# A change to a kernel

A Trainium2 kernel in Tile. Each change is traced through the code before it is run; then its result is given, and at the end why.

## The inputs

From the reference program:

~~~python
kernel_name = 'mk_adj_resnorm_d4_adj_512_889e3e'
~~~

The reference program's inputs, by name, type and shape:

~~~text
x: float32 [128, 128, 512]
adj: float32 [128, 128]
L0_gnn_weight: float32 [512, 512]
L0_gnn_bias: float32 [512]
L1_gnn_Wq: float32 [512, 512]
L1_gnn_Wk: float32 [512, 512]
L1_gnn_Wv: float32 [512, 512]
L2_gnn_W: float32 [512, 512]
L2_gnn_a: float32 [1024, 1]
L2_gnn_beta: float32 [1]
L3_gnn_b: float32 [128]
~~~

## The kernel

This version passes the check below. Parts that the changes do not touch are left out, as marked.

~~~python
from contextlib import ExitStack
import concourse.bass as bass
import concourse.tile as tile
from concourse import mybir
from concourse.masks import make_identity
from concourse._compat import with_exitstack
FP = mybir.dt.float32
AF = mybir.ActivationFunctionType
ALU = mybir.AluOpType
AX = mybir.AxisListType
EPS = 1e-5
ALPHA = 0.2
class InOrder:
    def __init__(self, tc, engine):
        self.tc, self.engine = tc, engine
    def __getattr__(self, name):
        op = getattr(self.engine, name)
        return lambda *args, **kw: self.tc.keep_in_program_order(op(*args, **kw))
@with_exitstack
def kernel_body(
    ctx: ExitStack,
    tc: tile.TileContext,
# ... lines 23 to 34 left out
):
# ... lines 36 to 38 left out
    B, N, D = x.shape
    P = 128
    assert N == P and D % P == 0
    K = D // P
    Q = P // 32
    H = D // 2
    G = 4
    NG = B // G
    WARM = 8
    assert B % G == 0 and K == 4
    const = ctx.enter_context(tc.tile_pool(name="const", bufs=1))
    data = ctx.enter_context(tc.tile_pool(name="data", bufs=2))
    work = ctx.enter_context(tc.tile_pool(name="work", bufs=1))
    small = ctx.enter_context(tc.tile_pool(name="small", bufs=2))
    psum = ctx.enter_context(tc.tile_pool(name="psum", bufs=1, space=bass.MemoryType.PSUM))
    dram = ctx.enter_context(tc.tile_pool(name="dram", bufs=2, space=bass.MemoryType.DRAM))
    def bank(name):
        return psum.tile([P, D], FP, tag="ps", name=name, bufs=2)
    def on_all(row, n):
        return bass.AP(tensor=row.tensor, offset=row.offset, ap=[[0, P], [1, n]])
    adj_sb = const.tile([P, P], FP)
    nc.sync.dma_start(adj_sb, adj)
    x1, x2, x3 = {}, {}, {}
    def load(g):
        x1[g] = data.tile([P, G, D], FP, tag="x1", name=f"x1_{g}", bufs=3)
        if g == 0:
            for b in range(G):
                nc.sync.dma_start(x1[g][:, b, :], x[b])
                if b == 1:
                    nc.sync.dma_start(bias_sb, on_all(bias0, D))
        else:
            sync.dma_start(x1[g], x[g * G : (g + 1) * G].rearrange("b n d -> n b d"))
    bias_sb = const.tile([P, D], FP)
    load(0)
    w0_sb = const.tile([P, K, D], FP)
    nc.scalar.dma_start(w0_sb, w0.rearrange("(k p) f -> p k f", p=P))
    wq_sb = work.tile([P, K, D], FP, tag="tv", name="wq_sb")
    nc.sync.dma_start(wq_sb, wq.rearrange("(k p) f -> p k f", p=P))
    wk_sb = work.tile([P, K, D], FP, tag="c", name="wk_sb")
    nc.sync.dma_start(wk_sb, wk.rearrange("(k p) f -> p k f", p=P))
    wv_sb = work.tile([P, K, D], FP, tag="xB", name="wv_sb")
    nc.sync.dma_start(wv_sb, wv.rearrange("(k p) f -> p k f", p=P))
    w2_sb = const.tile([P, K, D], FP)
    nc.sync.dma_start(w2_sb, w2.rearrange("(k p) f -> p k f", p=P))
    a_sb = data.tile([P, 2, D], FP, tag="x3", name="a_sb", bufs=1)
    nc.sync.dma_start(a_sb.rearrange("p s d -> p (s d)"), on_all(a2, 2 * D))
    beta_sb = const.tile([P, 1], FP)
    nc.sync.dma_start(beta_sb, on_all(beta, 1))
    b3_sb = const.tile([P, 1], FP)
    nc.sync.dma_start(b3_sb, b3.rearrange("(p o) -> p o", o=1))
    bias_halves = {0: bias_sb[:, :H], 2: bias_sb[:, H:]}
    ident = const.tile([P, P], FP)
    make_identity(nc, ident)
    for tag, n in (("r0", 1), ("r12", 1)):
        for i in range(n):
            r = psum.tile([P, 2, H], FP, tag=tag, name=f"first_{tag}_{i}", bufs=n)
            pe.matmul(r, ident, ident[:, None, :].to_broadcast([P, G, P]), start=True, stop=True)
    mhalf = const.tile([P, G], FP)
    dve.memset(mhalf, -0.5)
    adjT = const.tile([P, P], FP)
# ... lines 99 to 106 left out
    m_qk = const.tile([P, K, D], FP)
    wvT = const.tile([P, K, D], FP)
    wa = psum.tile([P, 2, D], FP, tag="wa", name="wa")
    wa_sum = const.tile([P, 2], FP)
    beta_i = const.tile([P, P], FP)
    beta_b = beta_i[:, None, :].to_broadcast([P, G, P])
    def weight_blocks(at, key, w, tag=None, inner_at=None):
        def blk(kh, ch):
            return w[:, 2 * kh : 2 * kh + 2, H * ch : H * ch + H]
        t = {}
        def factor(i):
            if i == 0:
                home, args = (const, {}) if tag is None else (data, dict(tag=tag))
                u = home.tile([P, 3, 2, H], FP, name=f"t_{key}", **args)
                t.update({1: blk(0, 1), 2: u[:, 0], 3: u[:, 1], 4: u[:, 2]})
                bw[key] = {
                    1: blk(0, 0), 2: blk(1, 0), 3: blk(1, 1), 4: t[4], 5: t[1], 6: t[2], 7: t[3],
                }
            to, left, op, right = (
                (3, blk(1, 1), ALU.subtract, blk(0, 1)),
                (2, t[3], ALU.add, blk(0, 0)),
                (4, blk(1, 0), ALU.subtract, t[2]),
                (1, blk(0, 1), ALU.subtract, blk(0, 0)),
            )[i]
            dve.tensor_tensor(t[to], left, right, op)
        def inner(i):
            b = bw[key][i]
            quad = {(k, c): b[:, k, c * P : (c + 1) * P] for k in range(2) for c in range(2)}
            v = const.tile([P, 4, P], FP, name=f"u{i}_{key}")
            u = {2: v[:, 0], 3: v[:, 1], 4: v[:, 2], 1: v[:, 3]}
            dve.tensor_tensor(u[3], quad[1, 1], quad[0, 1], ALU.subtract)
            dve.tensor_tensor(u[2], u[3], quad[0, 0], ALU.add)
            dve.tensor_tensor(u[4], quad[1, 0], u[2], ALU.subtract)
            dve.tensor_tensor(u[1], quad[0, 1], quad[0, 0], ALU.subtract)
            bw_inner[key, i] = {
                1: quad[0, 0], 2: quad[1, 0], 3: quad[1, 1], 4: u[4], 5: u[1], 6: u[2], 7: u[3],
            }
        for i in range(4):
            emit(at[i], factor, i)
        for n, i in enumerate((2, 4)):
            if inner_at is not None:
                emit(inner_at[n], inner, i)
    bw, bw_inner = {}, {}
    def prepare_v(c):
        pv = bank(f"p_wv{c}")
        for e in range(K):
            pe.transpose(pv[:, e * P : (e + 1) * P], wv_sb[:, e, c * P : (c + 1) * P], ident)
        act.copy(wvT[:, c, :], pv)
    col = const.tile([P, 2, K], FP)
    def prepare_dots(k):
        for i in range(2):
            scr = work.tile([P, D], FP, tag="scr", name=f"scr_wa_{i}_{k}")
# ... lines 159 to 167 left out
    def prepare_rows():
        for i in range(2):
            for k in range(K):
                pe.transpose(
                    wa[:, i, k * P : (k + 1) * P],
                    col[:, i, k : k + 1].to_broadcast([P, P]),
                    ident,
                )
    pieces = []
    def emit(at, f, *args):
        pieces.append((at, lambda: f(*args)))
    def each(at, f):
        for b in range(len(at)):
            emit(at[b], f, b)
    def row(at, step, n=G):
        return [at + i * step for i in range(n)]
    TABLE = dict(
# ... lines 185 to 191 left out
        move_rel=row(41.2, 0.1), inverse=[42.5], v=row(41.302, 1, 7),
        attend=[51.22, 52.54, 54.14, 54.51],
        residual=[51.6, 52.92, 54.5, 54.9], squares1=[52.0, 53.3, 54.9, 55.3],
        dots=[51.9, 53.3, 54.95, 55.6], norm1=[56.1], scale=[57.2],
        apply1=row(65.4, 0.33),
        spread=[57.3], leaky=[61.3], weighted=[63.2], greatest=[63.7], exps=[63.75],
        divide=[64.6], turn_att=[68.6], with_beta=[69.0], turn_blocks_2=[64.95], move_2=[65.0],
        gather=[70.051, 71.478, 72.808, 74.429],
        z_sums=row(75.0, 0.5), z_inner=[76.1, 76.4, 77.2, 77.5], z_w=row(76.69, 1, 7), exp=[84.1, 84.9, 96.0, 99.2],
        elu=[85.9, 86.7, 96.85, 99.9], norm2=[101.3], apply2=row(102.3, 0.33),
        widen=[103.95, 104.32, 105.44, 106.85], top=[104.4, 104.95, 105.85, 107.25],
        norm3=[108.1], apply3=row(108.6, 0.33), store=[110.0],
    )
    EARLY = dict(
        y=row(0.5, 1), y_sums=row(4.3, 0.5), y_w=row(7, 1, 7),
        stats0=row(14.4, 0.4), norm0=[16.2], m=row(28, 1, 7), scores=row(36.5, 1),
        masked=[39.95], squares=[40.4], turn_rel=[40.3], move_rel=row(41.2, 0.1),
        v=row(42, 1, 7), attend=row(50.6, 1), residual=row(51.0, 1), squares1=row(51.4, 1),
        norm1=[55.5],
    )
    FIRST = {
        0: dict(EARLY, stats0=row(15.8, 0.02), norm0=[15.95], apply0=row(18.0, 0.1), turn=row(20.4, 0.3),
                dots=[57.8, 58.75, 59.9, 60.6], scale=[61.2], spread=[62.0], leaky=[62.3], weighted=[62.9],
                greatest=[64.0], exps=[64.05], divide=[65.05], turn_blocks_2=[65.6], move_2=[65.65]),
        1: dict(y=row(-9.5, 0.3), y_sums=row(-4.0, 0.1), y_w=row(7, 1, 7), stats0=row(14.4, 0.4), norm0=[16.2], attend=[49.7, 52.43, 53.65, 54.02], apply0=row(18.0, 0.1), turn=row(20.3, 0.3),
                x_sums=row(22.5, 0.5)),
    }
    LAST = {
        NG - 3: dict(
            exp=[0.8, 10.5, 13.0, 18.0], elu=[4.4, 12.3, 17.2, 20.9], norm2=[23.3],
            apply2=row(24.6, 0.8), squares3=row(28.0, 0.8), widen=[44.7, 54.9, 55.0, 59.3],
            top=[45.6, 58.77, 58.78, 61.05], norm3=[64.32], apply3=row(66.0, 0.8), store=[69.0],
        ),
        NG - 2: dict(
            scale=[4.2], apply1=row(4.5, 0.9), spread=[6.9], leaky=[7.4], weighted=[9.0],
            greatest=[11.5], exps=[12.2], divide=[14.6], turn_att=[18.35], with_beta=[19.6],
            gather=row(33.1, 0.9), z_sums=row(37.0, 0.05),
            z_w=[37.2, 38.9, 41.0, 42.7, 44.9, 46.6, 48.3], exp=[50.3, 51.0, 53.0, 57.0],
            elu=[51.95, 54.2, 58.8, 64.35], norm2=[66.6], apply2=row(67.9, 0.8),
            widen=[69.3, 70.2, 74.5, 77.3], top=[74.3, 74.9, 76.2, 77.7], stats3=row(75.7, 0.05),
            norm3=[75.95], apply3=row(79.0, 0.8), store=[82.0],
        ),
        NG - 1: dict(
            load_w2=[-20.0], m=[0.0, 1.73, 3.46, 5.2, 7.4, 9.1, 10.8], scores=row(12.7, 0.9), masked=[16.4],
            squares=[17.2], turn_rel=[20.3], inverse=[19.0],
            v=[16.7, 18.4, 20.6, 22.3, 24.0, 25.8, 27.5],
            attend=row(29.4, 0.86), residual=row(30.4, 0.87), stats1=row(33.9, 0.1),
            norm1=[34.3], dots=row(34.4, 0.1), scale=[42.7], apply1=row(39.0, 0.8),
            spread=[44.0], leaky=[44.1], weighted=[45.6],
            greatest=[47.0], exps=row(48.0, 0.6), divide=row(48.7, 0.6),
            turn_att=row(49.2, 0.6), with_beta=row(49.7, 0.6), gather=[50.0, 50.9, 55.2, 59.6],
            z_w=[51.8, 56.1, 60.4, 63.9], exp=[55.3, 59.6, 63.9, 67.5],
            elu=[56.5, 62.0, 67.5, 70.9], norm2=[58.75, 64.3, 69.8, 73.2],
            apply2=[60.2, 65.8, 71.3, 74.7], widen=[67.45, 68.4, 73.4, 76.0],
            stats3=[61.1, 66.65, 74.1, 76.5], norm3=[62.0, 67.45, 74.2, 76.6],
            top=[69.86, 73.25, 75.5, 77.0],
            apply3=[70.9, 74.3, 76.4, 78.0], store=[71.8, 75.2, 77.3, 78.9],
        ),
    }
    SLOT = 2.48
    LAST_M = 28.0 * (NG - 1) + 28
    def times(g):
        t = {key: [28.0 * g + v for v in at] for key, at in TABLE.items()}
        t.update({key: [28.0 * g + v for v in at] for key, at in FIRST.get(g, {}).items()})
        t.update({key: [LAST_M + v / SLOT for v in at] for key, at in LAST.get(g, {}).items()})
        return t
    ORDER = (1, 2, 6, 5, 7, 3, 4)
    REGION = {1: 0, 6: 0, 7: 0, 4: 0, 2: 1, 5: 2, 3: 2}
    BLOCK = {1: (0, 0), 2: (0, 0), 6: (0, 1), 3: (0, 1), 5: (1, 1), 7: (1, 1), 4: (1, 0)}
    def left_factors(at, s, aT, tag, name, keep, inner_at=None):
        def blk(nh, kh):
            return s[aT][:, 2 * kh : 2 * kh + 2, 2 * P * nh : 2 * P * (nh + 1)]
        def first():
            sums = work.tile([P, 3 + keep, 2, 2 * P], FP, tag=tag, name=f"s_{name}")
            s1, s2, s4 = (sums[:, i] for i in range(3))
            s3 = sums[:, 3] if keep else blk(1, 0)
            s["f"] = {1: blk(0, 0), 2: blk(0, 1), 3: s4, 4: blk(1, 1), 5: s1, 6: s2, 7: s3}
            pool.tensor_tensor(s1, blk(1, 0), blk(1, 1), ALU.add)
# ... lines 270 to 273 left out
        def inner_sums(i):
# ... lines 275 to 279 left out
            if i == 0:
                v = work.tile([P, 3 + keep, 2, P], FP, tag=tag + "i", name=f"si_{name}")
# ... lines 282 to 298 left out
    def by_rows(p, a, b, first):
        for j in range(2):
            for k in range(2):
                pe.matmul(
                    p[:, j, :],
                    a[:, k, j * P : (j + 1) * P],
                    b[:, k, :],
                    start=(first and j == 0 and k == 0),
                    stop=(j == 1 and k == 1),
                    skip_group_check=True,
                )
    def by_columns(p, a, b, first):
        for c in range(2):
            for k in range(2):
                pe.matmul(
                    p[:, c, :],
                    b[:, k, c * P : (c + 1) * P],
                    a[:, k, :],
                    start=(first and c == 0 and k == 0),
                    stop=(c == 1 and k == 1),
                    skip_group_check=True,
                )
    SMALL = (
# ... lines 322 to 325 left out
    SMALL_BANK = {1: 0, 6: 0, 7: 0, 2: 1, 5: 2, 3: 2, 4: 3}
    STEPS = {
# ... lines 328 to 331 left out
        for key in ("m", "0", "v")
# ... lines 333 to 337 left out
    def inner_product(at, which, name, mul, s, w, c):
        columns = mul is by_columns
        q = {}
        def step(n):
            if n == 0:
                q["p"] = psum.tile([P, Q, P], FP, tag="pi", name=f"pi{which}_{name}", bufs=2)
# ... lines 344 to 367 left out
    def product(at, name, mul, s, w, c, fresh, begin=None, before=None, lead=0.7, inner=False):
        r = {}
        def fill(where):
            r[where] = region(where)
            act.copy(r[where], before[where][:, None, :].to_broadcast([P, 2, H]))
        def region(where):
            tag = ("r0", "pi", "r12")[where]
            return psum.tile(
                [P, 2, H], FP, tag=tag, name=f"r{where}_{name}", bufs=2 if tag == "pi" else 1
            )
        def step(i):
            if i == 1 and begin is not None:
                begin()
            where = REGION[i]
            first = i in (1, 2, 5)
            if first and before is not None and where in before:
                first = False
            elif first:
                r[where] = region(where)
            mul(r[where], s["f"][i], bw[w][i], first)
        def out(i):
            p, dst = r[REGION[i]], c(*BLOCK[i])
            if fresh and i in (1, 6, 5, 4):
                act.copy(dst, p)
            else:
                dve.tensor_tensor(dst, p, dst, ALU.add)
        def out_inner(i):
            p = r[REGION[i]]
            for block in (1, 1), (1, 0):
                dst = c(*(block if i == 7 else BLOCK[i]))
                if fresh and REGION[i] == 0:
                    act.copy(dst, p)
                else:
                    dve.tensor_tensor(dst, p, dst, ALU.add)
                if i != 7:
                    break
# ... lines 404 to 417 left out
    def rows_of(t):
        return lambda nh, ch: t()[:, 2 * nh : 2 * nh + 2, H * ch : H * ch + H]
    def stats(s, g, b, t):
        if b == 0:
            s["mv"] = small.tile([P, G, 2], FP, tag="mv", name=f"mv_{g}", bufs=6)
        st = small.tile([P, 6], FP, tag="st", name=f"st_{g}_{b}")
        dve.bn_stats(st, t)
        dve.bn_aggr(s["mv"][:, b, :], st)
    def sums_of(s, g):
        for key in ("add", "sq"):
            s[key] = small.tile([P, G], FP, tag=f"ln_{key}", name=f"{key}_{g}")
    def square(s, g, b, x):
        scr = work.tile([P, D], FP, tag="scr3", name=f"scr3_{g}_{b}")
        act.activation(scr, x, AF.Square, accum_out=s["sq"][:, b : b + 1])
    def norm(at, apply_at, s, g, t, from_sums=False):
        n = G // len(at)
        def spread(i):
            sl = slice(i * n, i * n + n)
            ve = small.tile([P, n], FP, tag=f"ve{n}", name=f"ve_{g}_{i}")
            if from_sums:
                m = small.tile([P, G, 1], FP, tag="mean", name=f"mean_{g}")
                s["mv"] = m
                m = m[:, :, 0]
                dve.tensor_scalar(m, s["add"], 1.0 / D, None, op0=ALU.mult)
                dve.tensor_scalar(
                    s["sq"], s["sq"], 1.0 / D, EPS, op0=ALU.mult, op1=ALU.add
                )
                dve.scalar_tensor_tensor(ve, m, -1.0, m, op0=ALU.mult, op1=ALU.mult)
                dve.tensor_tensor(ve, ve, s["sq"], ALU.add)
            else:
                dve.tensor_scalar(ve, s["mv"][:, sl, 1], EPS, None, op0=ALU.add)
            s["r", i] = small.tile([P, n], FP, tag=f"rstd{n}", name=f"rstd_{g}_{i}")
            pool.tensor_tensor(s["r", i], ve, mhalf[:, sl], ALU.pow)
        def shift(i):
            sl = slice(i * n, i * n + n)
            s["nm", i] = small.tile([P, n], FP, tag=f"nmean{n}", name=f"nmean_{g}_{i}")
            dve.scalar_tensor_tensor(
                s["nm", i], s["mv"][:, sl, 0], -1.0, s["r", i], op0=ALU.mult, op1=ALU.mult
            )
        def apply(b):
            i, j = b // n, b % n
            act.activation(
                t()[:, b, :],
                t()[:, b, :],
                AF.Identity,
                bias=s["nm", i][:, j : j + 1],
                scale=s["r", i][:, j : j + 1],
            )
        each(at, spread)
        for i in range(len(at)):
            emit(apply_at[i * n] - 0.1, shift, i)
        each(apply_at, apply)
    def layer0(g, t):
        s = {}
        def aggregate(b):
            if b == 0:
                s["yT"] = work.tile([P, K, G * P], FP, tag="aT_yz", name=f"yT_{g}")
# ... lines 475 to 491 left out
        product(
# ... lines 493 to 496 left out
            "0",
            rows_of(lambda: x1[g]),
            False,
            before=bias_halves,
            lead={0: 4.4, 1: 0.2}.get(g, 0.7),
            inner=inner,
        )
        each(t["stats0"], lambda b: stats(s, f"0_{g}", b, x1[g][:, b, :]))
        norm(t["norm0"], t["apply0"], s, f"0_{g}", lambda: x1[g])
    def layer1(g, t):
        s = {}
        summed = g < NG - 1
        def turn_blocks(b):
            if b == 0:
                s["xB"] = work.tile([P, Q, K, G, P // Q], FP, tag="xB", name=f"xB_{g}")
                s["xT"] = work.tile([P, K, G * P], FP, tag="aT_x", name=f"xT_{g}")
            dve.transpose(
                s["xB"][:, :, :, b, :].rearrange("p q k u -> p k q u"),
                x1[g][:, b, :].rearrange("p (k q u) -> p k q u", k=K, q=Q),
            )
        def move(a):
            n = P // Q
            for q in range(Q):
                sync.dma_start(
                    s["xT"][q * n : (q + 1) * n].rearrange("p k (b n) -> p (k b) n", b=G)[
                        :, :, a * n : (a + 1) * n
                    ],
                    s["xB"][a * n : (a + 1) * n, q].rearrange("p k b n -> p (k b) n"),
                )
        def turn(b):
            if b == 0:
                s["xT"] = work.tile([P, K, G * P], FP, tag="aT_x", name=f"xT_{g}")
            p = bank(f"p_xT_{g}_{b}")
            for k in range(K):
                pe.transpose(
                    p[:, k * P : (k + 1) * P], x1[g][:, b, k * P : (k + 1) * P], ident
                )
            act.copy(
                s["xT"][:, :, b * P : (b + 1) * P], p.rearrange("p (k n) -> p k n", k=K)
            )
        def begin_middle():
            s["tT"] = work.tile([P, K, G * P], FP, tag="tv", name=f"tT_{g}")
        def middle_block(nh, ch):
            return s["tT"][:, 2 * ch : 2 * ch + 2, 2 * P * nh : 2 * P * (nh + 1)]
# ... lines 541 to 551 left out
        def masked():
            s["rel"] = work.tile([P, G, P], FP, tag="e", name=f"rel_{g}", bufs=2)
            dve.tensor_tensor(
                s["rel"], s["p"].rearrange("p (b n) -> p b n", b=G), adjT_b, ALU.mult
            )
        def squares():
            s["n2"] = small.tile([P, G], FP, tag="n2", name=f"n2_{g}")
            for b in range(G):
                scr = work.tile([P, D], FP, tag="scr3", name=f"scr_rel_{g}_{b}")
                act.activation(
                    scr[:, :P], s["rel"][:, b, :], AF.Square, accum_out=s["n2"][:, b : b + 1]
                )
        def turn_rel():
            s["relB"] = work.tile([P, 2, Q, 2 * P // Q], FP, tag="blocks", name=f"relB_{g}", bufs=2)
            s["relT"] = work.tile([P, 2, 2 * P], FP, tag="relT", name=f"relT_{g}")
            for b in range(G):
                dve.transpose(
                    s["relB"][:, b // 2].rearrange("p q (u j) -> p q u j", j=2)[:, :, :, b % 2],
                    s["rel"][:, b, :].rearrange("p (q u) -> p q u", q=Q),
                )
        def turn_last():
            p = bank(f"p_relT_{g}")
            for b in range(G):
                pe.transpose(p[:, b * P : (b + 1) * P], s["rel"][:, b, :], ident)
            s["relT"] = work.tile([P, 2, 2 * P], FP, tag="relT", name=f"relT_{g}")
            act.copy(
                s["relT"].rearrange("p h (n j) -> p h j n", j=2),
                p.rearrange("p (h j n) -> p h j n", h=2, j=2),
            )
        def move_rel(a):
            n = P // Q
            for q in range(Q):
                sync.dma_start(
                    s["relT"][q * n : (q + 1) * n, :, 2 * a * n : 2 * (a + 1) * n],
                    s["relB"][a * n : (a + 1) * n, :, q, :],
                )
        def inverse():
            s["rn"] = small.tile([P, G], FP, tag="rn", name=f"rn_{g}")
            pool.tensor_tensor(s["rn"], s["n2"], mhalf, ALU.pow)
        def begin_values():
            s["v"] = work.tile([P, G, D], FP, tag="tv", name=f"v_{g}")
        def attend(b):
            s["o", b] = bank(f"p_o1_{g}_{b}")
            pe.matmul(
                s["o", b],
                s["relT"][:, b // 2, :].rearrange("p (n j) -> p n j", j=2)[:, :, b % 2],
                s["v"][:, b, :],
                start=True,
                stop=True,
            )
        def residual(b):
            if b == 0:
                x2[g] = data.tile([P, G, D], FP, tag="x2", name=f"x2_{g}")
                if summed:
                    sums_of(s, f"1_{g}")
            dve.scalar_tensor_tensor(
                x2[g][:, b, :],
                s["o", b],
                s["rn"][:, b : b + 1],
                x1[g][:, b, :],
                op0=ALU.mult,
                op1=ALU.add,
                **(dict(accum_out=s["add"][:, b : b + 1]) if summed else {}),
            )
        def dots(b):
            if b == 0:
                s["d"] = small.tile([P, 2, G], FP, tag="d12", name=f"d12_{g}")
            for i in range(2):
                scr = work.tile([P, D], FP, tag="scr", name=f"scr_{g}_{b}_{i}")
                dve.scalar_tensor_tensor(
                    scr,
                    x2[g][:, b, :],
                    1.0,
                    wa[:, i, :],
                    op0=ALU.mult,
                    op1=ALU.mult,
                    accum_out=s["d"][:, i, b : b + 1],
                )
        def scale_dots():
            for i in range(2):
                dve.scalar_tensor_tensor(
                    s["d"][:, i, :],
                    s["mv"][:, :, 0],
                    wa_sum[:, i : i + 1],
                    s["d"][:, i, :],
                    op0=ALU.mult,
                    op1=ALU.add,
                )
            dve.tensor_tensor(
                s["d"], s["d"], s["r", 0][:, None, :].to_broadcast([P, 2, G]), ALU.mult
            )
            s12[g] = s["d"]
# ... lines 644 to 662 left out
        product(
            t["v"], f"v_{g}", by_rows, s, "v", rows_of(lambda: s["v"]), True, begin_values,
            inner=inner,
        )
        each(t["attend"], attend)
        each(t["residual"], residual)
        if g == NG - 1:
            each(t["stats1"], lambda b: stats(s, f"1_{g}", b, x2[g][:, b, :]))
        each(t["dots"], dots)
        emit(t["scale"][0], scale_dots)
        if summed:
            each(t["squares1"], lambda b: square(s, f"1_{g}", b, x2[g][:, b, :]))
        norm(t["norm1"], t["apply1"], s, f"1_{g}", lambda: x2[g], summed)
    s12 = {}
    def layer2(g, t):
        s = {}
        late = g >= NG - 2
        summed = g < NG - 3
        def spread():
            if late or g == 0:
                p = bank(f"p_s2_{g}")
                for b in range(G):
                    pe.transpose(
                        p[:, b * P : (b + 1) * P],
                        s12[g][:, 1, b : b + 1].to_broadcast([P, P]),
                        ident,
                    )
                s["s2"] = p.rearrange("p (b n) -> p b n", b=G)
            else:
                line = dram.tile([P, G], FP, tag="s2", name=f"s2d_{g}")
                sync.dma_start(line, s12[g][:, 1, :])
                wide = work.tile([P, P, G], FP, tag="blocks", name=f"s2_{g}", bufs=2)
                sync.dma_start(
                    wide.rearrange("p n b -> p (n b)"),
                    line.rearrange("n b -> (n b)")[None, :].to_broadcast([P, P * G]),
                )
                s["s2"] = wide.rearrange("p n b -> p b n")
        def leaky():
            e = work.tile([P, G, P], FP, tag="e", name=f"e_{g}", bufs=2)
            dve.tensor_tensor(
                e,
                s["s2"],
                s12[g][:, 0, :, None].to_broadcast([P, G, P]),
                ALU.add,
            )
            dve.scalar_tensor_tensor(e, e, ALPHA, e, op0=ALU.mult, op1=ALU.max)
            s["e"] = e
        def weighted():
            pool.tensor_tensor(s["e"], s["e"], adj_b, ALU.mult)
        def greatest():
            s["nm"] = small.tile([P, G], FP, tag="nm", name=f"nm_{g}")
            dve.tensor_reduce(s["nm"], s["e"], AX.X, ALU.max, negate=True)
        def exps(i):
            if i == 0:
                s["sums"] = small.tile([P, G], FP, tag="sums", name=f"sums_{g}")
# ... lines 718 to 725 left out
        def divide(i):
            rs = small.tile([P, n], FP, tag=f"rs{n}", name=f"rs_{g}_{i}")
# ... lines 728 to 738 left out
        def turn_att(i):
            s["p", i] = psum.tile([P, D], FP, tag="pi", name=f"p_eT_{g}_{i}", bufs=2)
            for b in range(i * n, i * n + n):
                pe.transpose(s["p", i][:, b * P : (b + 1) * P], s["e"][:, b, :], ident)
        def with_beta(i):
            if i == 0:
                s["eT"] = work.tile([P, G, P], FP, tag="eT", name=f"eT_{g}")
            dve.tensor_tensor(
                s["eT"][:, i * n : i * n + n, :],
                s["p", i].rearrange("p (b n) -> p b n", b=G)[:, i * n : i * n + n, :],
                beta_b[:, i * n : i * n + n, :],
                ALU.add,
            )
        def turn_blocks():
            s["eB"] = work.tile([P, Q, G, P // Q], FP, tag="blocks", name=f"eB_{g}", bufs=2)
            dve.transpose(
                s["eB"].rearrange("p q b u -> p b q u"),
                s["e"].rearrange("p b (q u) -> p b q u", q=Q),
            )
        def move():
            m = P // Q
            blocks = dram.tile([P, Q, G * m], FP, tag="eB", name=f"eBd_{g}")
            sync.dma_start(blocks, s["eB"].rearrange("p q b u -> p q (b u)"))
            eT = work.tile([P, Q, G, m], FP, tag="eT", name=f"eT_{g}")
# ... lines 763 to 768 left out
        def gather(b):
            if b == 0:
                s["zT"] = work.tile([P, K, G * P], FP, tag="aT_yz", name=f"zT_{g}")
# ... lines 772 to 783 left out
        def begin():
            s["c"] = work.tile([P, G, D], FP, tag="c", name=f"c_{g}")
            for b in range(G):
                s["c", b] = s["c"][:, b, :]
        def load_again():
            s["w2"] = data.tile([P, K, D], FP, tag="x1", name="w2_again", bufs=3)
            sync.dma_start(s["w2"], w2.rearrange("(k p) f -> p k f", p=P))
        def direct(b):
            tag = ("r0", "pi")[b % 2]
            s["c", b] = psum.tile([P, D], FP, tag=tag, name=f"c_{g}_{b}", bufs=1 + b % 2)
# ... lines 794 to 801 left out
        def exp(b):
            s["m", b] = work.tile([P, D], FP, tag="m", name=f"m_{g}_{b}", bufs=2)
            act.activation(s["m", b], s["c", b], AF.Exp)
        def elu(b):
            if b == 0:
                if g < NG - 2:
                    x3[g] = data.tile([P, G, D], FP, tag="x3", name=f"x3_{g}", bufs=1)
                elif g < NG - 1:
                    x3[g] = work.tile([P, G, D], FP, tag="tv", name=f"x3_{g}")
                else:
                    x3[g] = work.tile([P, G, D], FP, tag="xB", name=f"x3_{g}")
            x = x3[g][:, b, :]
            dve.scalar_tensor_tensor(
                x, s["c", b], 0.0, x2[g][:, b, :], op0=ALU.max, op1=ALU.add
            )
            if summed:
                if b == 0:
                    sums_of(s, f"2_{g}")
                dve.scalar_tensor_tensor(
                    x, s["m", b], 1.0, x, op0=ALU.min, op1=ALU.add,
                    accum_out=s["add"][:, b : b + 1],
                )
            else:
                dve.scalar_tensor_tensor(x, s["m", b], 1.0, x, op0=ALU.min, op1=ALU.add)
                stats(s, f"2_{g}", b, x)
        n = G // len(t["exps"])
        emit(t["spread"][0], spread)
        emit(t["leaky"][0], leaky)
# ... lines 830 to 832 left out
        each(t["divide"], divide)
        if late:
            each(t["turn_att"], turn_att)
            each(t["with_beta"], with_beta)
# ... lines 837 to 840 left out
        if g < NG - 1:
            left_factors(t["z_sums"], s, "zT", "s_yz", f"z_{g}", 0, None if late else t["z_inner"])
            product(
                t["z_w"], f"z_{g}", by_rows, s, "2", rows_of(lambda: s["c"]), True, begin,
                inner=not late,
            )
        else:
            emit(t["load_w2"][0], load_again)
            each(t["z_w"], direct)
        each(t["exp"], exp)
        each(t["elu"], elu)
        if summed:
            each([v + 0.7 for v in t["elu"]], lambda b: square(s, f"2_{g}", b, x3[g][:, b, :]))
        norm(t["norm2"], t["apply2"], s, f"2_{g}", lambda: x3[g], summed)
    def layer3(g, t):
        s = {}
        def widen(b):
            other = {
                (NG - 3, 1): "pi", (NG - 3, 2): "r12", (NG - 2, 0): "pi", (NG - 2, 1): "r12",
                (NG - 1, 3): "pi", (NG - 2, 3): "r12",
            }.get((g, b))
            if other is None:
                s["a", b] = bank(f"p_a_{g}_{b}")
            else:
                s["a", b] = psum.tile(
                    [P, D], FP, tag=other, name=f"p_a_{g}_{b}", bufs=2 if other == "pi" else 1
                )
            pe.matmul(s["a", b], adjT, x3[g][:, b, :], start=True, stop=True)
        def squares(b):
            if b == 0:
                for key in ("sq", "sum", "top", "r"):
                    s[key] = small.tile([P, G], FP, tag=f"l3_{key}", name=f"{key}_{g}", bufs=2)
            scr = work.tile([P, D], FP, tag="scr3", name=f"scr3_{g}_{b}")
            act.activation(scr, x3[g][:, b, :], AF.Square, accum_out=s["sq"][:, b : b + 1])
        def top(b):
            x = x3[g][:, b, :]
            mx = small.tile([P, 1], FP, tag="mx", name=f"mx_{g}_{b}")
            dve.tensor_reduce(mx, s["a", b], AX.X, ALU.max)
            tp = s["top"][:, b : b + 1]
            act.activation(tp, mx, AF.Relu, bias=b3_sb)
            act.activation(x, x, AF.Identity, bias=tp, accum_out=s["sum"][:, b : b + 1])
        def spread(i):
            sl = slice(i * n, i * n + n)
            s["mean", i] = small.tile([P, n], FP, tag=f"l3_mean{n}", name=f"mean3_{g}_{i}")
            dve.tensor_scalar(s["mean", i], s["sum"][:, sl], -1.0 / D, None, op0=ALU.mult)
            d = small.tile([P, n], FP, tag=f"l3_d{n}", name=f"d3_{g}_{i}")
            dve.tensor_tensor(d, s["mean", i], s["top"][:, sl], ALU.add)
            dve.scalar_tensor_tensor(d, d, -1.0, d, op0=ALU.mult, op1=ALU.mult)
            dve.tensor_scalar(s["sq"][:, sl], s["sq"][:, sl], 1.0 / D, EPS, op0=ALU.mult, op1=ALU.add)
            dve.tensor_tensor(d, d, s["sq"][:, sl], ALU.add)
            pool.tensor_tensor(s["r"][:, sl], d, mhalf[:, sl], ALU.pow)
        def shift(i):
            sl = slice(i * n, i * n + n)
            dve.tensor_tensor(s["mean", i], s["mean", i], s["r"][:, sl], ALU.mult)
        def apply(b):
            x = x3[g][:, b, :]
            act.activation(
                x,
                x,
                AF.Identity,
                bias=s["mean", b // n][:, b % n : b % n + 1],
                scale=s["r"][:, b : b + 1],
            )
        def store(i):
            for b in range(i * n, i * n + n):
                sync.dma_start(out[g * G + b], x3[g][:, b, :])
        def spread_early(i):
            sl = slice(i * n, i * n + n)
            ve = small.tile([P, n], FP, tag=f"ve{n}", name=f"ve3_{g}_{i}")
            dve.tensor_scalar(ve, s["mv"][:, sl, 1], EPS, None, op0=ALU.add)
            s["r", i] = small.tile([P, n], FP, tag=f"l3_r{n}", name=f"r3_{g}_{i}")
            pool.tensor_tensor(s["r", i], ve, mhalf[:, sl], ALU.pow)
        def top_late(b):
            if b == 0:
                s["top"] = small.tile([P, G], FP, tag="l3_top", name=f"top_{g}", bufs=2)
            mx = small.tile([P, 1], FP, tag="mx", name=f"mx_{g}_{b}")
            dve.tensor_reduce(mx, s["a", b], AX.X, ALU.max)
            tp = s["top"][:, b : b + 1]
            dve.tensor_scalar(tp, mx, b3_sb, 0.0, op0=ALU.add, op1=ALU.max)
        def shift_late(i):
            sl = slice(i * n, i * n + n)
            s["mean", i] = small.tile([P, n], FP, tag=f"l3_mean{n}", name=f"mean3_{g}_{i}")
            m = s["mean", i]
            dve.tensor_tensor(m, s["mv"][:, sl, 0], s["top"][:, sl], ALU.add)
            dve.tensor_tensor(m, s["top"][:, sl], m, ALU.subtract)
            dve.tensor_tensor(m, m, s["r", i], ALU.mult)
        def apply_late(b):
            x = x3[g][:, b, :]
            act.activation(
                x,
                x,
                AF.Identity,
                bias=s["mean", b // n][:, b % n : b % n + 1],
                scale=s["r", b // n][:, b % n : b % n + 1],
            )
        n = G // len(t["store"])
        each(t["widen"], widen)
        if g < NG - 2:
            squared = t.get("squares3", [v - 0.1 for v in t["widen"]])
            each(squared, squares)
            each(t["top"], top)
            each(t["norm3"], spread)
            for i in range(len(t["norm3"])):
                emit(t["apply3"][i * n] - 0.1, shift, i)
            each(t["apply3"], apply)
        else:
            each(t["stats3"], lambda b: stats(s, f"3_{g}", b, x3[g][:, b, :]))
            each(t["norm3"], spread_early)
            each(t["top"], top_late)
            for i in range(len(t["norm3"])):
                emit(t["top"][i * n + n - 1] + 0.01, shift_late, i)
            each(t["apply3"], apply_late)
        each(t["store"], store)
    emit(
        6.0,
        lambda: dve.tensor_tensor(
            bias_halves[2], bias_halves[2], bias_halves[0], ALU.subtract
        ),
    )
    weight_blocks(row(-1, 0), "0", w0_sb, inner_at=[30.0, 30.2])
    weight_blocks([11.85, 11.86, 12.85, 12.86], "k", wk_sb, tag="x2")
    qk = {"qT": wq_sb}
    left_factors(row(12.0, 0.1), qk, "qT", "s_x", "q", 1)
    product(row(14, 1, 7), "qk", by_rows, qk, "k", rows_of(lambda: m_qk), True)
    weight_blocks([19.8, 19.81, 20.9, 20.91], "m", m_qk, inner_at=[31.0, 32.0])
    each(row(21.0, 0.1), prepare_v)
    each([29.8, 30.4, 34.0, 34.5], prepare_dots)
    emit(34.9, lambda: dve.tensor_scalar(beta_i, ident, beta_sb, None, op0=ALU.mult))
    weight_blocks(row(36.0, 1.0), "v", wvT, inner_at=[39.6, 40.0])
    emit(49.0, prepare_rows)
    emit(57.76, lambda: dve.tensor_reduce(wa_sum, wa, AX.X, ALU.add, negate=True))
    weight_blocks(row(72.3, 0.1), "2", w2_sb, inner_at=[73.0, 73.1])
    for g in range(NG):
        for layer in (layer0, layer1, layer2, layer3):
            layer(g, times(g))
    for _, f in sorted(pieces, key=lambda p: p[0]):
        f()
_INS = ['x', 'adj', 'L0_gnn_weight', 'L0_gnn_bias', 'L1_gnn_Wq', 'L1_gnn_Wk', 'L1_gnn_Wv',
        'L2_gnn_W', 'L2_gnn_a', 'L2_gnn_beta', 'L3_gnn_b']
_OUTS = [((128, 128, 512), 'float32')]
def kernel(**inputs):
# ... lines 982 to 988 left out
    for name in _INS:
        a = _np.ascontiguousarray(inputs[name])
        arrays[f"in_{name}_dram"] = a
        args.append(nc.dram_tensor(f"in_{name}_dram", a.shape, _mybir.dt.from_np(a.dtype), kind="ExternalInput").ap())
    for i, (shape, dtype) in enumerate(_OUTS):
        dt = _mybir.dt.from_np(_np.dtype(dtype))
        args.append(nc.dram_tensor(f"out_{i}_dram", shape, dt, kind="ExternalOutput").ap())
# ... lines 996 to 1001 left out
~~~

## The check

Each version is built for the chip and then run in the instruction-level simulator with its race detector on. The run must end, and the outputs must be finite and agree with the reference within bounds. A version can fail by a data race, a semaphore race, a deadlock, NaN or inf, wrong values, a read of memory that it has not written, or a refusal by the build. The simulator fills memory that was never written with NaN and refuses most reads of bytes that still belong to an earlier tile. Tile gives a tile its slot at its first write; tiles of one tag take their slots in the order in which the code first writes them, while other ready work may be reordered; a deadlock over slots is found when the kernel is built.

## Change 1, to the kernel above

~~~diff
--- before.py
+++ after.py
@@ -57,35 +57,34 @@
     def on_all(row, n):
         return bass.AP(tensor=row.tensor, offset=row.offset, ap=[[0, P], [1, n]])
     adj_sb = const.tile([P, P], FP)
-    nc.sync.dma_start(adj_sb, adj)
+    sync.dma_start(adj_sb, adj)
     x1, x2, x3 = {}, {}, {}
     def load(g):
         x1[g] = data.tile([P, G, D], FP, tag="x1", name=f"x1_{g}", bufs=3)
         if g == 0:
             for b in range(G):
-                nc.sync.dma_start(x1[g][:, b, :], x[b])
-                if b == 1:
-                    nc.sync.dma_start(bias_sb, on_all(bias0, D))
+                sync.dma_start(x1[g][:, b, :], x[b])
         else:
             sync.dma_start(x1[g], x[g * G : (g + 1) * G].rearrange("b n d -> n b d"))
     bias_sb = const.tile([P, D], FP)
     load(0)
+    sync.dma_start(bias_sb, on_all(bias0, D))
     w0_sb = const.tile([P, K, D], FP)
-    nc.scalar.dma_start(w0_sb, w0.rearrange("(k p) f -> p k f", p=P))
+    sync.dma_start(w0_sb, w0.rearrange("(k p) f -> p k f", p=P))
     wq_sb = work.tile([P, K, D], FP, tag="tv", name="wq_sb")
-    nc.sync.dma_start(wq_sb, wq.rearrange("(k p) f -> p k f", p=P))
+    sync.dma_start(wq_sb, wq.rearrange("(k p) f -> p k f", p=P))
     wk_sb = work.tile([P, K, D], FP, tag="c", name="wk_sb")
-    nc.sync.dma_start(wk_sb, wk.rearrange("(k p) f -> p k f", p=P))
+    sync.dma_start(wk_sb, wk.rearrange("(k p) f -> p k f", p=P))
     wv_sb = work.tile([P, K, D], FP, tag="xB", name="wv_sb")
-    nc.sync.dma_start(wv_sb, wv.rearrange("(k p) f -> p k f", p=P))
+    sync.dma_start(wv_sb, wv.rearrange("(k p) f -> p k f", p=P))
     w2_sb = const.tile([P, K, D], FP)
-    nc.sync.dma_start(w2_sb, w2.rearrange("(k p) f -> p k f", p=P))
+    sync.dma_start(w2_sb, w2.rearrange("(k p) f -> p k f", p=P))
     a_sb = data.tile([P, 2, D], FP, tag="x3", name="a_sb", bufs=1)
-    nc.sync.dma_start(a_sb.rearrange("p s d -> p (s d)"), on_all(a2, 2 * D))
+    sync.dma_start(a_sb.rearrange("p s d -> p (s d)"), on_all(a2, 2 * D))
     beta_sb = const.tile([P, 1], FP)
-    nc.sync.dma_start(beta_sb, on_all(beta, 1))
+    sync.dma_start(beta_sb, on_all(beta, 1))
     b3_sb = const.tile([P, 1], FP)
-    nc.sync.dma_start(b3_sb, b3.rearrange("(p o) -> p o", o=1))
+    sync.dma_start(b3_sb, b3.rearrange("(p o) -> p o", o=1))
     bias_halves = {0: bias_sb[:, :H], 2: bias_sb[:, H:]}
     ident = const.tile([P, P], FP)
     make_identity(nc, ident)
@@ -198,7 +197,7 @@
         divide=[64.6], turn_att=[68.6], with_beta=[69.0], turn_blocks_2=[64.95], move_2=[65.0],
         gather=[70.051, 71.478, 72.808, 74.429],
         z_sums=row(75.0, 0.5), z_inner=[76.1, 76.4, 77.2, 77.5], z_w=row(76.69, 1, 7), exp=[84.1, 84.9, 96.0, 99.2],
-        elu=[85.9, 86.7, 96.85, 99.9], norm2=[101.3], apply2=row(102.3, 0.33),
+        elu=[85.9, 86.7, 96.85, 99.9], squares2=[86.6, 87.4, 97.55, 100.6], norm2=[101.3], apply2=row(102.3, 0.33),
         widen=[103.95, 104.32, 105.44, 106.85], top=[104.4, 104.95, 105.85, 107.25],
         norm3=[108.1], apply3=row(108.6, 0.33), store=[110.0],
     )
@@ -218,7 +217,7 @@
     }
     LAST = {
         NG - 3: dict(
-            exp=[0.8, 10.5, 13.0, 18.0], elu=[4.4, 12.3, 17.2, 20.9], norm2=[23.3],
+            exp=[0.8, 10.5, 13.0, 18.0], elu=[4.4, 12.3, 17.2, 20.9], squares2=[6.1, 14, 18.9, 22.6], norm2=[23.3],
             apply2=row(24.6, 0.8), squares3=row(28.0, 0.8), widen=[44.7, 54.9, 55.0, 59.3],
             top=[45.6, 58.77, 58.78, 61.05], norm3=[64.32], apply3=row(66.0, 0.8), store=[69.0],
         ),
@@ -227,7 +226,7 @@
             greatest=[11.5], exps=[12.2], divide=[14.6], turn_att=[18.35], with_beta=[19.6],
             gather=row(33.1, 0.9), z_sums=row(37.0, 0.05),
             z_w=[37.2, 38.9, 41.0, 42.7, 44.9, 46.6, 48.3], exp=[50.3, 51.0, 53.0, 57.0],
-            elu=[51.95, 54.2, 58.8, 64.35], norm2=[66.6], apply2=row(67.9, 0.8),
+            elu=[51.95, 54.2, 58.8, 64.35], squares2=[53.65, 55.9, 60.5, 66.05], norm2=[66.6], apply2=row(67.9, 0.8),
             widen=[69.3, 70.2, 74.5, 77.3], top=[74.3, 74.9, 76.2, 77.7], stats3=row(75.7, 0.05),
             norm3=[75.95], apply3=row(79.0, 0.8), store=[82.0],
         ),
@@ -235,13 +234,13 @@
             load_w2=[-20.0], m=[0.0, 1.73, 3.46, 5.2, 7.4, 9.1, 10.8], scores=row(12.7, 0.9), masked=[16.4],
             squares=[17.2], turn_rel=[20.3], inverse=[19.0],
             v=[16.7, 18.4, 20.6, 22.3, 24.0, 25.8, 27.5],
-            attend=row(29.4, 0.86), residual=row(30.4, 0.87), stats1=row(33.9, 0.1),
+            attend=row(29.4, 0.86), residual=row(30.4, 0.87), squares1=[31.3, 32.17, 33.04, 33.91],
             norm1=[34.3], dots=row(34.4, 0.1), scale=[42.7], apply1=row(39.0, 0.8),
             spread=[44.0], leaky=[44.1], weighted=[45.6],
             greatest=[47.0], exps=row(48.0, 0.6), divide=row(48.7, 0.6),
             turn_att=row(49.2, 0.6), with_beta=row(49.7, 0.6), gather=[50.0, 50.9, 55.2, 59.6],
             z_w=[51.8, 56.1, 60.4, 63.9], exp=[55.3, 59.6, 63.9, 67.5],
-            elu=[56.5, 62.0, 67.5, 70.9], norm2=[58.75, 64.3, 69.8, 73.2],
+            elu=[56.5, 62.0, 67.5, 70.9], squares2=[58.2, 63.7, 69.2, 72.6], norm2=[58.75, 64.3, 69.8, 73.2],
             apply2=[60.2, 65.8, 71.3, 74.7], widen=[67.45, 68.4, 73.4, 76.0],
             stats3=[61.1, 66.65, 74.1, 76.5], norm3=[62.0, 67.45, 74.2, 76.6],
             top=[69.86, 73.25, 75.5, 77.0],
@@ -428,22 +427,17 @@
             s[key] = small.tile([P, G], FP, tag=f"ln_{key}", name=f"{key}_{g}")
     def square(s, g, b, x):
         scr = work.tile([P, D], FP, tag="scr3", name=f"scr3_{g}_{b}")
-        act.activation(scr, x, AF.Square, accum_out=s["sq"][:, b : b + 1])
-    def norm(at, apply_at, s, g, t, from_sums=False):
+        act.activation(scr, x, AF.Square, scale=D**-0.5, accum_out=s["sq"][:, b : b + 1])
+    def variance(ve, add, sq):
+        dve.scalar_tensor_tensor(ve, add, -1.0 / D**2, add, op0=ALU.mult, op1=ALU.mult)
+        dve.scalar_tensor_tensor(ve, sq, EPS, ve, op0=ALU.add, op1=ALU.add)
+    def norm(at, apply_at, s, g, t, from_sums=False, sums=None):
         n = G // len(at)
         def spread(i):
             sl = slice(i * n, i * n + n)
             ve = small.tile([P, n], FP, tag=f"ve{n}", name=f"ve_{g}_{i}")
             if from_sums:
-                m = small.tile([P, G, 1], FP, tag="mean", name=f"mean_{g}")
-                s["mv"] = m
-                m = m[:, :, 0]
-                dve.tensor_scalar(m, s["add"], 1.0 / D, None, op0=ALU.mult)
-                dve.tensor_scalar(
-                    s["sq"], s["sq"], 1.0 / D, EPS, op0=ALU.mult, op1=ALU.add
-                )
-                dve.scalar_tensor_tensor(ve, m, -1.0, m, op0=ALU.mult, op1=ALU.mult)
-                dve.tensor_tensor(ve, ve, s["sq"], ALU.add)
+                variance(ve, s["add"][:, sl], s["sq"][:, sl])
             else:
                 dve.tensor_scalar(ve, s["mv"][:, sl, 1], EPS, None, op0=ALU.add)
             s["r", i] = small.tile([P, n], FP, tag=f"rstd{n}", name=f"rstd_{g}_{i}")
@@ -451,8 +445,9 @@
         def shift(i):
             sl = slice(i * n, i * n + n)
             s["nm", i] = small.tile([P, n], FP, tag=f"nmean{n}", name=f"nmean_{g}_{i}")
+            mean, scale = (s["add"][:, sl], -1.0 / D) if from_sums else (s["mv"][:, sl, 0], -1.0)
             dve.scalar_tensor_tensor(
-                s["nm", i], s["mv"][:, sl, 0], -1.0, s["r", i], op0=ALU.mult, op1=ALU.mult
+                s["nm", i], mean, scale, s["r", i], op0=ALU.mult, op1=ALU.mult
             )
         def apply(b):
             i, j = b // n, b % n
@@ -462,6 +457,7 @@
                 AF.Identity,
                 bias=s["nm", i][:, j : j + 1],
                 scale=s["r", i][:, j : j + 1],
+                **({} if sums is None else dict(accum_out=sums()["add"][:, b : b + 1])),
             )
         each(at, spread)
         for i in range(len(at)):
@@ -505,7 +501,6 @@
         norm(t["norm0"], t["apply0"], s, f"0_{g}", lambda: x1[g])
     def layer1(g, t):
         s = {}
-        summed = g < NG - 1
         def turn_blocks(b):
             if b == 0:
                 s["xB"] = work.tile([P, Q, K, G, P // Q], FP, tag="xB", name=f"xB_{g}")
@@ -557,7 +552,7 @@
         def squares():
             s["n2"] = small.tile([P, G], FP, tag="n2", name=f"n2_{g}")
             for b in range(G):
-                scr = work.tile([P, D], FP, tag="scr3", name=f"scr_rel_{g}_{b}")
+                scr = work.tile([P, D], FP, tag="scr3", name=f"sq_{g}_{b}")
                 act.activation(
                     scr[:, :P], s["rel"][:, b, :], AF.Square, accum_out=s["n2"][:, b : b + 1]
                 )
@@ -602,8 +597,7 @@
         def residual(b):
             if b == 0:
                 x2[g] = data.tile([P, G, D], FP, tag="x2", name=f"x2_{g}")
-                if summed:
-                    sums_of(s, f"1_{g}")
+                sums_of(s, f"1_{g}")
             dve.scalar_tensor_tensor(
                 x2[g][:, b, :],
                 s["o", b],
@@ -611,7 +605,7 @@
                 x1[g][:, b, :],
                 op0=ALU.mult,
                 op1=ALU.add,
-                **(dict(accum_out=s["add"][:, b : b + 1]) if summed else {}),
+                accum_out=s["add"][:, b : b + 1],
             )
         def dots(b):
             if b == 0:
@@ -631,7 +625,7 @@
             for i in range(2):
                 dve.scalar_tensor_tensor(
                     s["d"][:, i, :],
-                    s["mv"][:, :, 0],
+                    s["add"],
                     wa_sum[:, i : i + 1],
                     s["d"][:, i, :],
                     op0=ALU.mult,
@@ -666,18 +660,14 @@
         )
         each(t["attend"], attend)
         each(t["residual"], residual)
-        if g == NG - 1:
-            each(t["stats1"], lambda b: stats(s, f"1_{g}", b, x2[g][:, b, :]))
         each(t["dots"], dots)
         emit(t["scale"][0], scale_dots)
-        if summed:
-            each(t["squares1"], lambda b: square(s, f"1_{g}", b, x2[g][:, b, :]))
-        norm(t["norm1"], t["apply1"], s, f"1_{g}", lambda: x2[g], summed)
+        each(t["squares1"], lambda b: square(s, f"1_{g}", b, x2[g][:, b, :]))
+        norm(t["norm1"], t["apply1"], s, f"1_{g}", lambda: x2[g], True)
     s12 = {}
     def layer2(g, t):
         s = {}
         late = g >= NG - 2
-        summed = g < NG - 3
         def spread():
             if late or g == 0:
                 p = bank(f"p_s2_{g}")
@@ -814,16 +804,11 @@
             dve.scalar_tensor_tensor(
                 x, s["c", b], 0.0, x2[g][:, b, :], op0=ALU.max, op1=ALU.add
             )
-            if summed:
-                if b == 0:
-                    sums_of(s, f"2_{g}")
-                dve.scalar_tensor_tensor(
-                    x, s["m", b], 1.0, x, op0=ALU.min, op1=ALU.add,
-                    accum_out=s["add"][:, b : b + 1],
-                )
-            else:
-                dve.scalar_tensor_tensor(x, s["m", b], 1.0, x, op0=ALU.min, op1=ALU.add)
-                stats(s, f"2_{g}", b, x)
+            if b == 0:
+                sums_of(s, f"2_{g}")
+            dve.scalar_tensor_tensor(
+                x, s["m", b], 1.0, x, op0=ALU.min, op1=ALU.add, accum_out=s["add"][:, b : b + 1]
+            )
         n = G // len(t["exps"])
         emit(t["spread"][0], spread)
         emit(t["leaky"][0], leaky)
@@ -849,9 +834,17 @@
             each(t["z_w"], direct)
         each(t["exp"], exp)
         each(t["elu"], elu)
-        if summed:
-            each([v + 0.7 for v in t["elu"]], lambda b: square(s, f"2_{g}", b, x3[g][:, b, :]))
-        norm(t["norm2"], t["apply2"], s, f"2_{g}", lambda: x3[g], summed)
+        each(t["squares2"], lambda b: square(s, f"2_{g}", b, x3[g][:, b, :]))
+        norm(
+            t["norm2"], t["apply2"], s, f"2_{g}", lambda: x3[g], True,
+            (lambda: sums3(g)) if late else None,
+        )
+    of_x3 = {}
+    def sums3(g):
+        if g not in of_x3:
+            of_x3[g] = {}
+            sums_of(of_x3[g], f"3_{g}")
+        return of_x3[g]
     def layer3(g, t):
         s = {}
         def widen(b):
@@ -871,7 +864,9 @@
                 for key in ("sq", "sum", "top", "r"):
                     s[key] = small.tile([P, G], FP, tag=f"l3_{key}", name=f"{key}_{g}", bufs=2)
             scr = work.tile([P, D], FP, tag="scr3", name=f"scr3_{g}_{b}")
-            act.activation(scr, x3[g][:, b, :], AF.Square, accum_out=s["sq"][:, b : b + 1])
+            act.activation(
+                scr, x3[g][:, b, :], AF.Square, scale=D**-0.5, accum_out=s["sq"][:, b : b + 1]
+            )
         def top(b):
             x = x3[g][:, b, :]
             mx = small.tile([P, 1], FP, tag="mx", name=f"mx_{g}_{b}")
@@ -886,8 +881,7 @@
             d = small.tile([P, n], FP, tag=f"l3_d{n}", name=f"d3_{g}_{i}")
             dve.tensor_tensor(d, s["mean", i], s["top"][:, sl], ALU.add)
             dve.scalar_tensor_tensor(d, d, -1.0, d, op0=ALU.mult, op1=ALU.mult)
-            dve.tensor_scalar(s["sq"][:, sl], s["sq"][:, sl], 1.0 / D, EPS, op0=ALU.mult, op1=ALU.add)
-            dve.tensor_tensor(d, d, s["sq"][:, sl], ALU.add)
+            dve.scalar_tensor_tensor(d, s["sq"][:, sl], EPS, d, op0=ALU.add, op1=ALU.add)
             pool.tensor_tensor(s["r"][:, sl], d, mhalf[:, sl], ALU.pow)
         def shift(i):
             sl = slice(i * n, i * n + n)
@@ -907,7 +901,7 @@
         def spread_early(i):
             sl = slice(i * n, i * n + n)
             ve = small.tile([P, n], FP, tag=f"ve{n}", name=f"ve3_{g}_{i}")
-            dve.tensor_scalar(ve, s["mv"][:, sl, 1], EPS, None, op0=ALU.add)
+            variance(ve, sums3(g)["add"][:, sl], sums3(g)["sq"][:, sl])
             s["r", i] = small.tile([P, n], FP, tag=f"l3_r{n}", name=f"r3_{g}_{i}")
             pool.tensor_tensor(s["r", i], ve, mhalf[:, sl], ALU.pow)
         def top_late(b):
@@ -921,7 +915,9 @@
             sl = slice(i * n, i * n + n)
             s["mean", i] = small.tile([P, n], FP, tag=f"l3_mean{n}", name=f"mean3_{g}_{i}")
             m = s["mean", i]
-            dve.tensor_tensor(m, s["mv"][:, sl, 0], s["top"][:, sl], ALU.add)
+            dve.scalar_tensor_tensor(
+                m, sums3(g)["add"][:, sl], 1.0 / D, s["top"][:, sl], op0=ALU.mult, op1=ALU.add
+            )
             dve.tensor_tensor(m, s["top"][:, sl], m, ALU.subtract)
             dve.tensor_tensor(m, m, s["r", i], ALU.mult)
         def apply_late(b):
@@ -944,7 +940,7 @@
                 emit(t["apply3"][i * n] - 0.1, shift, i)
             each(t["apply3"], apply)
         else:
-            each(t["stats3"], lambda b: stats(s, f"3_{g}", b, x3[g][:, b, :]))
+            each(t["stats3"], lambda b: square(sums3(g), f"3_{g}", b, x3[g][:, b, :]))
             each(t["norm3"], spread_early)
             each(t["top"], top_late)
             for i in range(len(t["norm3"])):
@@ -968,7 +964,10 @@
     emit(34.9, lambda: dve.tensor_scalar(beta_i, ident, beta_sb, None, op0=ALU.mult))
     weight_blocks(row(36.0, 1.0), "v", wvT, inner_at=[39.6, 40.0])
     emit(49.0, prepare_rows)
-    emit(57.76, lambda: dve.tensor_reduce(wa_sum, wa, AX.X, ALU.add, negate=True))
+    def sum_rows():
+        dve.tensor_reduce(wa_sum, wa, AX.X, ALU.add)
+        dve.tensor_scalar(wa_sum, wa_sum, -1.0 / D, None, op0=ALU.mult)
+    emit(57.76, sum_rows)
     weight_blocks(row(72.3, 0.1), "2", w2_sb, inner_at=[73.0, 73.1])
     for g in range(NG):
         for layer in (layer0, layer1, layer2, layer3):
~~~

### Trace

1. The diff, hunk by hunk.
 - Startup DMAs move from `nc.sync`/`nc.scalar` to `sync`; the `bias_sb` load moves behind `load(0)`.
 - TABLE and LAST gain `squares2`; NG-1 trades `stats1` for `squares1`.
 - `square` gains `scale=D**-0.5`; new `variance`; `norm` drops the `mean` tile and takes `sums`; `shift` reads `s["add"]`; `apply` may write `accum_out`.
 - `layer1`: the scratch tile in `squares` becomes `sq_{g}_{b}`; sums are always made; `scale_dots` reads `s["add"]`.
 - `layer2`: sums for every g; `sums3(g)` adds further tiles of tags `ln_add` and `ln_sq`.
 - `layer3`: squares scaled; `spread`, `spread_early`, `shift_late` and `stats3` use sums.
 - `wa_sum` is multiplied by -1/D in the new `sum_rows`.

2. Startup. Does any DMA now wait on something later? `sync` is already used by the `else` branch of `load`. The destinations are first tiles of their tags (`tv`, `c`, `xB`, `x3`, `x1`) or `const`, so none waits for a slot. `bias_sb` is written before the emitted subtract at 6.0, which runs after all the DMA lines. Only timing moves.

3. Arithmetic. Square with scale D^-0.5 yields x²/D per element, so `sq` is sum(x²)/D. `variance` gives -add²/D² + sq + EPS, the former value. `shift` uses add·(-1/D)·r, which is -mean·r. `scale_dots` formerly used mean·(-sum wa); it now uses add·(sum wa·(-1/D)), which is equal. `shift_late`: m = add/D + top, then top - m = -mean, then times r; unchanged. In `layer3` `spread`, d = -(mean)² + sq + EPS with scaled sq; unchanged. Values hold.

4. Operands. `accum_out` on an ACT Identity is already used by `top`. `variance` is DVE on SBUF with an immediate and [P, n] slices; `ve` is written before its second read. Per-column reads with n = 1 at g = 31 touch column b of `add` and `sq`, written by elu(b), squares2(b), and for layer 3 by apply(b) and stats3(b). For b = 0 at g = 31: elu 56.5, squares2 58.2, norm2 58.75, apply2 60.2, stats3 61.1, norm3 62.0. Each writer precedes its reader, so nothing unwritten is read.

5. Names. Scratch `sq_{g}_{b}` with g = 1, b = 0 spells `sq_1_0`, and `sums_of(s, "1_0")` also names a tile `sq_1_0`. They have different pools and tags (`work`/`scr3` against `small`/`ln_sq`). The printed lines do not show whether the builder objects to equal names; no fault is charged to this.

6. Slots of `ln_add` in the steady state. Pool `small` has `bufs=2`, and `sums_of` passes no `bufs`. Formerly `add` died at `spread`, because the mean was copied to tag `mean`; now `shift` and `scale_dots` extend its life. Relative to group h, tile 1_h lives from residual(0) at 51.6 to shift at 65.3. Tile 2_{h-1} lives from 57.9 to 74.2. Tile 1_{h+1} starts at 79.6. Two are live at most. Group 0: 1_0 from 51.0 to 65.3; 1_1 from 79.6 to 93.3; 2_0 from 85.9 to 102.2; 1_2 from 107.6. This fits as well.

7. Slots in the tail. NG = 32 and LAST_M = 28·31 + 28 = 896; LAST times are 896 + v/2.48.
 - 1_30: residual(0) at 891.6, last read shift at 897.71.
 - 2_29: elu(0) at 897.77, last read shift at 905.82.
 - 1_31: 908.26 to scale_dots at 913.22.
 - 2_30: elu(0) v = 51.95, 916.95; spread v = 66.6, 922.85; shift just before v = 67.9, 923.28.
 - 2_31: elu(0) v = 56.5, 918.78; its last shift, for b = 3, at 926.02.
 - 3_31: first write by apply(0) of group 31, v = 60.2, 920.27, through `accum_out=sums()["add"][:, b : b + 1]`.
 - 3_30: first write by apply(0) of group 30, v = 67.9, 923.38.
 At 920.27 tile 3_31 is the third of its tag while 2_30 and 2_31 both still have readers to come.

8. Question: can the write of 3_31 simply wait until 2_30 is released? Release of 2_30 requires its `spread` (`variance(ve, s["add"][:, sl], s["sq"][:, sl])`) and its `shift`. For g = 30, `norm2` has one entry, so n = 4 and that spread reads all four columns of `sq`. Column 3 is written by `square` at `squares2` v = 66.05, on `act`. The waiting instruction is `act.activation(... AF.Identity ... accum_out=...)` at v = 60.2, also on `act` and earlier in the sorted pieces.

9. Does anything let the later square pass the earlier apply? The class `InOrder` wraps every op in `self.tc.keep_in_program_order`. The assignment of `act`, `dve` and the rest is in lines left out, but the names are used like `InOrder` wrappers. With that order, an apply that waits for a slot also holds what is ordered behind it on the same engine. With program order kept, the chain is: apply(31, 0) waits for the slot of 2_30; that slot waits for spread(30); spread(30) waits for square(30, 3); square(30, 3) stands behind apply(31, 0).

10. A second chain through `dve`. `spread_early(0)` of group 31 at v = 62.0 reads `sums3(31)["add"]`, so it needs apply(31, 0). It stands ahead of elu(30, 3) at 64.35 and spread(30) at 66.6 on the same engine. Those are needed to release 2_30. So the DVE order closes a cycle on its own too.

11. Could the other slot free first? 2_31 is read by shift(3) near v = 74.7, after elu(31, 3) at v = 70.9, and those stand behind the same blocked work. No free slot remains: 1_31 was released earlier, and its slot is among the two now taken. `ln_sq` repeats the pattern: 2_30 first written at 53.65, 2_31 at 58.2, 3_31 at 61.1 by `stats3`, while 2_30's reader is at 66.6.

12. Remaining places. `st` and `mv` have fewer users. The new `scr3` tiles are written and released on `act` alone, in the order written, so waiting for their slot closes no cycle. `sum_rows` rewrites `wa_sum` at 57.76, before scale_dots(0) at 61.2, as a tracked dependency.

13. Weighing. The arithmetic and first writes close. The tail needs three live tiles of `ln_add` with two slots, and both the ACT and the DVE order put the release behind the waiting work. The cycle follows from the printed times for any duration of the ops. The forecast is a slot deadlock, found when the kernel is built. The residual doubt is the unseen definition of `act` and `dve`, and the equal names in step 5.

Verdict before the run: it deadlocks (chance of passing: 5 in 100).

### Result

The version deadlocked.

~~~text
DeadlockException: Deadlock detected!
Tile add_3_31_18781 (needed by I-18783, InstActivation from kernel.py::18) is waiting for a slot of tag 'ln_add' of pool 'small' (bufs=2); all of that tag's slots are held by add_2_30_18717, add_2_31_18747.
If the tiles on a line above must be live at the same time, raise bufs= for their tag or give some of them another tag.
  line 995, in kernel: with _tile.TileContext(nc) as tc:
~~~

## Trying a fix

Steps 7 to 11 found this fault. In the message, `add_3_31_18781` is step 7's third `ln_add` tile, needed by activation I-18783; `add_2_30_18717` and `add_2_31_18747` hold both slots (`bufs=2`). The shared `sums_of` can supply three slots, also curing step 11's `ln_sq` repeat.

~~~diff
--- before.py
+++ after.py
@@ -425,5 +425,5 @@
     def sums_of(s, g):
         for key in ("add", "sq"):
-            s[key] = small.tile([P, G], FP, tag=f"ln_{key}", name=f"{key}_{g}")
+            s[key] = small.tile([P, G], FP, tag=f"ln_{key}", name=f"{key}_{g}", bufs=3)
     def square(s, g, b, x):
         scr = work.tile([P, D], FP, tag="scr3", name=f"scr3_{g}_{b}")
~~~

Three slots hold 2_30, 2_31 and 3_31. Tile 3_30 is written only after the last reader of 2_30 for both tags, so no fourth is needed. Space should not grow: the two added [P, G] slots replace the two of the removed `mean` tag. A later deadlock or a value fault may still be hidden, since scheduling stopped here, but the recounted writes and reads hold. Chance of passing: 90 in 100.

The patched version passed the check.

The run confirms that three slots for `ln_add` and `ln_sq` let the build order every instruction, and the check's simulated outputs agree; the patched version was not run on a chip. The patch cures the fault for the check, adds no wait and keeps the whole change. No run tested `ln_sq` with two slots alone, so its own need for a third rests on the printed times.

## Why change 1 failed

A tag needs as many slots as it has tiles whose first write to last use overlap, if the work that frees a slot is ordered behind the write that waits for one. This follows from Tile giving a slot at first write.

Before the change the tail was protected: `summed` left out layer 2 sums for the last three groups, and layer 3 took no tile of either `ln_` tag.

On a chip. The build stops while the instructions are being ordered, so no program exists and nothing reaches a chip.

The trace in hindsight. Steps 7 and 8 decided it: three overlapping tiles in the tail, and a release that needs work ordered behind the waiting apply. Step 10's DVE cycle also recounts, with 62.0 before 64.35 and 66.6.

Step 9 took `act` and `dve` to be `InOrder` wrappers, though their assignments are left out; the message fits that reading.

Step 5's equal names `sq_1_0` remain in the patched version, so they do not fail this check. The rewritten arithmetic of step 3 also passes there.

To carry over. When a change makes a helper allocate further tiles under a shared tag, list first write and last use for each tile of the tag, in the steady state and in the irregular first and last groups. Where more of them overlap than the tag has slots, check whether the work that frees a slot stands behind the instruction waiting for it.
